# A change to a kernel

A Trainium2 kernel in raw Bass. Each change is traced through the code before it is run; then its result is given, and at the end why.

## The inputs

The reference program's inputs, by name, type and shape:

~~~text
x: float32 [4, 256, 512]
ctx_4096: float32 [4, 64, 512]
g_xattn: float32 [2]
g_ffn: float32 [2]
L0_xattn_Wq: float32 [512, 4096]
L0_xattn_bq: float32 [4096]
L0_xattn_Wkv: float32 [512, 2048]
L0_xattn_bkv: float32 [2048]
L0_xattn_Wo: float32 [4096, 512]
L0_xattn_bo: float32 [512]
L0_ffn_w_gate_up: float32 [2752, 512]
L0_ffn_w_down: float32 [512, 1376]
L1_xattn_Wq: float32 [512, 4096]
L1_xattn_Wk: float32 [512, 1024]
L1_xattn_Wv: float32 [512, 1024]
L1_xattn_Wo: float32 [4096, 512]
L1_xattn_q_norm_w: float32 [128]
L1_xattn_k_norm_w: float32 [128]
L1_ffn_base_W: float32 [512, 512]
L1_ffn_gate_W: float32 [28, 512]
L1_ffn_lora_A: float32 [28, 8, 512]
L1_ffn_lora_B: float32 [28, 512, 8]
~~~

## The kernel

This version passes the check below. Parts that the changes do not touch are left out, as marked.

~~~python
import math
import concourse.bass as bass
from concourse import mybir
from contextlib import ExitStack
F32 = mybir.dt.float32
F32R = mybir.dt.float32r
ALU = mybir.AluOpType
ACT = mybir.ActivationFunctionType
AX = mybir.AxisListType
PART = 128
BATCH, SEQ, HID = 4, 256, 512
CTX = 64
CH = HID // PART
NT = BATCH * SEQ // PART
HD = 128
NKV = 8
GH = 4
# ... lines 18 to 25 left out
KVW = CH * 2 * HD
CTX_SHIFT, SHIFT = 32, 48
QW = GH * HID
def f(ap):
    return ap.bitcast(F32)
def mm3(pe, out, w, m, start, stop):
    pe.matmul(out, w[1], m[0], start=start, stop=False)
    pe.matmul(out, w[0], m[1], start=False, stop=False)
    return pe.matmul(out, w[0], m[0], start=False, stop=stop)
def by_head(ap):
    return ap.rearrange("p (h n) -> p h n", h=GH)
# ... lines 37 to 43 left out
    def dve_stats(self, dve, c, t):
        k, m = self.k, NT * c + t
        dve.bn_stats(k.ln_st[:, t, :], k.x[:, t, :]).then_inc(self.stats, 1)
        dve.wait_ge(self.stats, m + 1)
        dve.bn_aggr(k.ln_mv[:, t, :], k.ln_st[:, t, :]).then_inc(self.mv, 1)
    def pool_rstd(self, pool, c, t):
        k, m = self.k, NT * c + t
        pool.wait_ge(self.mv, m + 1)
        pool.tensor_scalar(k.ln_rs[:, t:t + 1], k.ln_mv[:, t, 1:2], LN_EPS, float(HD) if c == 0 else 1.0, ALU.add, ALU.mult)
        pool.tensor_scalar(k.ln_nb[:, t:t + 1], k.ln_mv[:, t, 0:1], -1.0, None, ALU.mult).then_inc(self.ms, 1)
        pool.wait_ge(self.ms, 2 * m + 1)
        pool.tensor_tensor(k.ln_rs[:, t:t + 1], k.ln_rs[:, t:t + 1], k.minus_half[:, 0:1], ALU.pow).then_inc(self.ms, 1)
        pool.wait_ge(self.ms, 2 * m + 2)
        pool.tensor_tensor(k.ln_nb[:, t:t + 1], k.ln_nb[:, t:t + 1], k.ln_rs[:, t:t + 1], ALU.mult).then_inc(self.rstd, 1)
# ... lines 58 to 65 left out
    def pe_turn(self, pe, c, t, bank):
        k, m = self.k, NT * c + t
        pe.wait_ge(self.xn, m + 1)
        if m >= 2:
            pe.wait_ge(self.split, m - 1)
        for i in range(CH):
            last = pe.transpose(bank[:, i * PART:(i + 1) * PART], k.xn_tok[:, t % 2, i * PART:(i + 1) * PART], k.ident[:, :])
        last.then_inc(self.turned, 1)
    def act_hi(self, act, c, t, bank):
        k, m = self.k, NT * c + t
        act.wait_ge(self.turned, m + 1)
        act.activation(k.xnT[0][:, :, t * PART:(t + 1) * PART], bank.rearrange("p (c q) -> p c q", c=CH),
                       ACT.Copy).then_inc(self.hi_done, 1)
# ... lines 79 to 83 left out
def attn0_phase(nc, k, sem, ln):
    in_ctx, in_x, in_small, in_bo = sem("in_ctx"), [sem(f"in_x{t}") for t in range(4)], sem("in_small"), sem("in_bo")
    ident0, ident, gates, gbo_done, ctx_hi, ctx_lo, xn_one, bo_added = (
        sem(n) for n in ("ident0", "ident", "gates", "gbo", "ctx_hi", "ctx_lo", "xn_one", "bo_added"))
    kv_in, q_in, o_in, kv_hi, q_hi, o_hi, kv_lo, q_lo, o_lo, bias_in = (
        sem("a0_" + n) for n in ("kv_in", "q_in", "o_in", "kv_hi", "q_hi", "o_hi", "kv_lo", "q_lo", "o_lo", "bias_in"))
    q_row_set, q_shifted = sem("a0_q_row_set"), sem("a0_q_shifted")
    prep_full, prep_hi, prep_free, s_full, nb_ready, p_exp, p_rec, p_ready, pt_full, pt_hi, pt_lo, o_full, x_done = (
        sem("a0_" + n) for n in ("prep_full", "prep_hi", "prep_free", "s_full", "nb", "p_exp", "p_rec",
# ... lines 93 to 98 left out
    LAST_ORDER = sum(OWN_PREP.values(), [])
# ... lines 100 to 106 stand in the diff
    LAST = slice(HID - 1, HID)
    wq4, wo4 = [by_head(w[:, :]) for w in k.w_q0], [by_head(w[:, :]) for w in k.w_o0]
    wkv4 = [w[:, :].rearrange("p (c n) -> p c n", c=CH) for w in k.w_kv]
    ctx4 = [w[:, :].rearrange("p (c n) -> p c n", c=CH) for w in k.ctxT]
    raw_q4 = by_head(k.raw_q[:, :])
    s_bank, pt_bank, o_bank = [k.bank[3], k.bank[4]], k.bank[5], [k.bank[6], k.bank[7]]
# ... lines 113 to 116 left out
    def place(base, fill, nxt=True):
# ... lines 118 to 123 left out
    def steps_fills(s, nxt, first=False):
# ... lines 125 to 130 left out
    def late_tile(s, first):
        return LATE.get(s) if first else None
    def late_bank(s):
        return o_bank[s % 2]
# ... lines 135 to 138 left out
    def head_bank(t):
# ... lines 140 to 145 stand in the diff
        n = width[kind] // CONV[kind]
# ... lines 147 to 177 left out
    def gpsimd(pool):
        def hi_piece(kind, i):
            s = piece(kind, i)
            return pool.tensor_copy(wts[kind][0][:, s], raw[kind][:, s]).then_inc(hi_of[kind], 1)
        def lo_piece(kind, g, i):
            s = piece(kind, i)
            pool.wait_ge(hi_of[kind], CONV[kind] * g + i + 1)
            pool.tensor_tensor(wts[kind][1][:, s], raw[kind][:, s], f(wts[kind][0][:, s]), ALU.subtract).then_inc(lo_of[kind], 1)
        def next_ready(g, t):
            if t == 0:
                pool.wait_ge(q_in, 16 * g + 16)
            elif 3 <= t < 6:
                pool.wait_ge(q_shifted, CONV["q"] * g + t - 2)
            elif t == 6:
                pool.wait_ge(q_shifted, CONV["q"] * g + GH)
# ... lines 193 to 196 left out
        def next_split(g, t):
            if t == 0:
# ... lines 199 to 208 stand in the diff
                    hi_piece("o", h)
                for h in range(1, GH):
                    lo_piece("o", g, h)
        def split_kv(g, used):
            pool.wait_ge(kv_in, 16 * g + 16)
            pool.wait_ge(prep_free, used)
            pool.tensor_tensor(k.bias[:, :], k.raw_kv[:, KVW:KVW + GH + 2], k.zeros[:, :], ALU.add).then_inc(bias_in, 1)
            for i in range(CONV["kv"]):
                hi_piece("kv", i)
            for i in range(CONV["kv"]):
                lo_piece("kv", g, i)
        def p_scale(g, t):
            pool.wait_ge(p_rec, NT * g + t + 1)
# ... lines 222 to 246 stand in the diff
                if nxt:
# ... lines 248 to 251 left out
                elif t == 2:
# ... lines 253 to 261 stand in the diff
        pool.wait_ge(ident0, 1)
        pool.affine_select(out=k.ident[:, :], in_=k.ident[:, :], compare_op=ALU.not_equal, fill=1.0,
                           base=0, pattern=[[-1, PART]], channel_multiplier=1).then_inc(ident, 1)
        pool.wait_ge(ctx_lo, 1)
# ... lines 266 to 273 stand in the diff
            lo_piece("o", 0, i)
# ... lines 275 to 279 left out
    def vector(dve):
        def head_kv_lo(i):
            p = piece("kv", i)
            dve.wait_ge(kv_hi, i + 1)
            dve.tensor_tensor(k.w_kv[1][:, p], k.raw_kv[:, p], f(k.w_kv[0][:, p]), ALU.subtract).then_inc(kv_lo, 1)
# ... lines 285 to 293 left out
        def head_q_lo(h):
            p = piece("q", h)
            dve.wait_ge(q_hi, h + 1)
            dve.tensor_tensor(k.w_q0[1][:, p], k.raw_q[:, p], f(k.w_q0[0][:, p]), ALU.subtract).then_inc(q_lo, 1)
        def prep(base, fill, nxt=True):
# ... lines 299 to 326 left out
        def body(g, nxt):
            base, first = HEAD + FILLS * g, isinstance(g, int) and g == 0
            for s in range(NT + 3):
                n = NT * g + s
                if s >= 4:
                    x_add(g, s - 4)
                    if not nxt and s - 4 <= LN_TILES:
                        dve.wait_ge(x_done, n - 3)
# ... lines 335 to 342 left out
                for fill in fills:
                    prep(base, fill, nxt)
# ... lines 345 to 351 stand in the diff
                if late_tile(s, first):
# ... lines 353 to 366 left out
        dve.wait_ge(kv_in, 16)
        bias_copy(dve).then_inc(bias_in, 1)
# ... lines 369 to 373 left out
        for h in range(2):
            head_q_lo(h)
# ... lines 376 to 393 stand in the diff
            body(g, True)
        body(NKV - 1, False)
        ln.dve_lo(dve, 1, LN_TILES, ln_bank(LN_TILES))
    def scalar(act):
        def prep(base, fill, nxt=True):
# ... lines 399 to 413 left out
        def q_shift(g, h):
# ... lines 415 to 417 left out
            act.activation(raw_q4[:, h, 0:HID - 1], raw_q4[:, h, 0:HID - 1], ACT.Identity,
                           bias=k.q_last[:, h:h + 1]).then_inc(q_shifted, 1)
        def body(g, nxt):
# ... lines 421 to 435 stand in the diff
                        last = act.activation(k.p0[:, s % 4, h * CTX:(h + 1) * CTX],
# ... lines 437 to 442 stand in the diff
                    q_shift(g + 1, s - 3)
# ... lines 444 to 447 left out
        def head_hi(kind, i):
            p = piece(kind, i)
            act.activation(wts[kind][0][:, p], raw[kind][:, p], ACT.Copy).then_inc(hi_of[kind], 1)
# ... lines 451 to 469 left out
        for t in range(EARLY):
# ... lines 471 to 473 left out
            prep(None, HEAD_WK[t + 2])
# ... lines 475 to 480 stand in the diff
        act.wait_ge(in_bo, 16)
        act.activation(k.gbo[:, :], k.bo[:, :], ACT.Copy, scale=k.gate[:, 0:1]).then_inc(gbo_done, 1)
# ... lines 483 to 485 left out
    def tensor(pe):
        def prep(base, fill, g, nxt=True):
            (at, bank), kind = place(base, fill, nxt), fill[0]
            if not (isinstance(at, int) and at < 3):
                pe.wait_ge(prep_free, at - 2)
# ... lines 491 to 520 left out
        def body(g, first, nxt):
            base = HEAD + FILLS * g
            for s in range(NT + 3):
# ... lines 524 to 526 left out
                if s < NT:
                    if s == 0:
                        pe.wait_ge(prep_free, base - 1)
# ... lines 530 to 534 left out
                    for c in range(CH):
# ... lines 536 to 548 stand in the diff
                    t = s - 3
                    pe.wait_ge(pt_lo, n - 2)
                    if t == 0:
                        pe.wait_ge(prep_free, place(base, ("vw", 3, 0), nxt)[0] + 1)
                    if t == 4:
                        pe.wait_ge(prep_free, place(base, ("vw", 3, 1), nxt)[0] + 1)
                    if not (first and t < 2):
                        pe.wait_ge(x_done, n - 4)
                    if late_tile(s - 1, first):
                        pe.wait_ge(ln.split, late_tile(s - 1, first) + 1)
                    for hp in range(2):
# ... lines 560 to 568 stand in the diff
                    ln.pe_turn(pe, 1, s - 6, ln_bank(s - 6))
# ... lines 570 to 574 left out
        prep(None, HEAD_WK[1], 0)
# ... lines 576 to 581 stand in the diff
            body(g, False, True)
# ... lines 583 to 620 left out
    def w_lo(eng, n):
        raw, hi, lo = chunk(n)
        eng.wait_ge(k.gu_whi, n + 1)
        eng.tensor_tensor(lo, raw, f(hi), ALU.subtract).then_inc(k.gu_wlo, 1)
# ... lines 625 to 630 left out
    h_hi, h_lo, o_full, x_done = sem("f0_h_hi"), sem("f0_h_lo"), sem("f0_o_full"), k.f0_x_done
# ... lines 632 to 642 left out
    def ln_tiles(n):
        if 0 <= n < 3:
            return 1, 5 + n, o_bank[n]
        if IC + 1 <= n < IC + 5:
            return 2, n - IC - 1, o_bank[n - IC - 1]
        return None
# ... lines 649 to 773 left out
    def split_kv(dve):
        dve.wait_ge(k.a1_in["kv"], 16)
        dve.tensor_copy(k.w_kv[0][:, :], raw["kv"]).then_inc(k.a1_kv_whi, 2)
        dve.wait_ge(k.a1_kv_whi, 2)
        dve.tensor_tensor(k.w_kv[1][:, :], raw["kv"], f(k.w_kv[0][:, :]), ALU.subtract).then_inc(k.a1_kv_wlo, 2)
# ... lines 779 to 792 left out
    k.pT = [sb(scope, "pT1_hi", [3, 2, GH, PART], F32R), sb(scope, "pT1_lo", [2, 2, GH, PART], F32R)]
    k.oT = pair(scope, "oT1", [2, GH, PART])
    k.q_raw, k.k_raw = sb(scope, "q_raw", [2, GH * HD]), sb(scope, "k_raw", [3, HD])
    k.p1 = sb(scope, "p1", [2, GH, SEQ + CTX])
    k.dump, k.rk = sb(scope, "dump", [2 * GH + 3, HD]), small(scope, "rk", [3])
    k.ssq, k.rq, k.mx, k.nb, k.rs, k.rinv = (small(scope, n, [2 * GH]) for n in ("ssq", "rq", "mx", "nb", "rs", "rinv"))
def attn1_phase(nc, k, sem, ln):
# ... lines 800 to 803 left out
    kv_full, kv_hi, kv_split, cx_full, cx_hi, cx_split = sems("kv_full", "kv_hi", "kv_split", "cx_full", "cx_hi", "cx_split")
    q_full, q_copied, pv_full, pv_hi, pv_split, d_full, x_added = sems(
        "q_full", "q_copied", "pv_full", "pv_hi", "pv_split", "d_full", "x_added")
    t_full, t_hi, t_split, kt_full, kt_hi, kt_split, qt_full, qt_hi, qt_split = sems(
        "t_full", "t_hi", "t_split", "kt_full", "kt_hi", "kt_split", "qt_full", "qt_hi", "qt_split")
    ssk_ready, rk_ms, rk_ready, k_scaled, ssq_ready, rq_ms, rq_ready = sems(
        "ssk", "rk_ms", "rk", "k_scaled", "ssq", "rq_ms", "rq")
    kc_copied = sem("a1_kc_copied")
    s_full, mx_ready, nb_ready, exp_done, rinv_ready, p_scaled, stats_set, p_scaled_pool = sems(
        "s_full", "mx", "nb", "exp", "rinv", "p_scaled", "stats_set", "p_scaled_pool")
    CONV = {"kv": 2, "q": 4, "o": 4}
    KEYS, UNITS = SEQ + CTX, NKV * BATCH
    bx, by = k.bank[4:6], k.bank[6:8]
    halves = (slice(0, 64), slice(64, PART))
    PAIRS = [(0, 0), (0, 1), (1, 0), (1, 1)]
    ctx4 = [w[:, :].rearrange("p (c n) -> p c n", c=CH) for w in k.ctxT]
# ... lines 820 to 823 left out
    cols = {"kv": CH * 2 * HD, "q": CH * GH * HD, "o": GH * HID}
# ... lines 825 to 833 stand in the diff
    def x_bank(b, kind, j=0, alone=False):
# ... lines 835 to 839 left out
    def ln_tiles(n):
        if not isinstance(n, int):
            return []
        return {1: [(2, 6), (2, 7)], UNITS - 2: [(3, 0), (3, 1)], UNITS - 1: [(3, 2), (3, 3)]}.get(n, [])
# ... lines 844 to 873 left out
    ffn1 = Ffn1(k, sem, ln, free={"kv": kv_wlo, "q": q_wlo, "exp": exp_done, "scores": s_full, "w_kv": kv_full,
                                  "turned": t_split, "x": x_added, "whi": kv_whi}, conv=CONV, units=UNITS)
# ... lines 876 to 880 left out
        for kind in ("kv", "q", "o"):
# ... lines 882 to 885 left out
        def p_scale(n, j):
            tile, hp = PAIRS[j]
            p = k.p1[:, tile, 2 * hp:2 * hp + 2, :]
            pool.wait_ge(rinv_ready, 4 * n + j + 1)
            pool.tensor_tensor(p, p, k.rinv[:, stat(j)].unsqueeze(2).to_broadcast([PART, 2, KEYS]),
                               ALU.mult).then_inc(p_scaled_pool, 1)
# ... lines 892 to 913 left out
    def vector(dve):
        def w_lo(kind, g, i):
            src, hi, lo = weights(kind, g, i)
            dve.wait_ge(whi[kind], CONV[kind] * g + i + 1)
            dve.tensor_tensor(lo, src, f(hi), ALU.subtract).then_inc(wlo[kind], 1)
        def t_lo(u, b, j):
# ... lines 920 to 925 left out
            else:
                for i in range(2):
                    last = dve.tensor_tensor(shared(k.pT[0], tile, 1 - i, i), two(bank[halves[i], 0:SEQ]),
                                             f(shared(k.pT[0], tile, i, i)), ALU.subtract)
# ... lines 930 to 941 stand in the diff
# ... lines 942 to 947 left out
        def q_lo(n, b, tile, alone=False):
            dve.wait_ge(qt_hi, 2 * n + tile + 1)
            dve.tensor_tensor(k.qT[1][:, tile, :, :], by_head(x_bank(b, "q", tile, alone)),
                              f(k.qT[0][:, tile, :, :]), ALU.subtract).then_inc(qt_split, 1)
        def row_max(n, j):
            dve.wait_ge(s_full, 4 * n + j + 1)
            dve.tensor_reduce(k.mx[:, stat(j)], s_pair(j), AX.X, ALU.max).then_inc(mx_ready, 1)
            if j == 0:
                dve.wait_ge(rq_ready, n + 1)
            dve.wait_ge(mx_ready, 4 * n + j + 1)
            dve.scalar_tensor_tensor(out=k.nb[:, stat(j)], in0=k.mx[:, stat(j)], scalar=-1.0, in1=k.rq[:, stat(j)],
                                     op0=ALU.mult, op1=ALU.mult).then_inc(nb_ready, 1)
        def scale_p(n, j):
# ... lines 961 to 966 left out
            for hh in range(2):
                p = k.p1[:, tile, 2 * hp + hh, :]
                last = dve.tensor_scalar(p, p, k.rinv[:, 2 * j + hh:2 * j + hh + 1], None, ALU.mult)
# ... lines 970 to 976 stand in the diff
            if b % 2 == 0:
                dve.wait_ge(kc_copied, 2 * g + b // 2 + 1)
            for i in range(3 if b % 2 == 0 else 2):
# ... lines 980 to 991 stand in the diff
            for b in range(BATCH):
                n, prev = BATCH * g + b, not (first and b == 0)
                u, conv = n - 1, pieces(g, b)
                if prev:
                    for tile in ln_tiles(u)[1:]:
# ... lines 997 to 1002 stand in the diff
# ... lines 1003 to 1007 left out
                if prev and b == 0:
                    w_lo("q", g, CONV["q"] - 1)
# ... lines 1010 to 1025 stand in the diff
                dve.wait_ge(kt_hi, n + 1)
# ... lines 1027 to 1037 left out
                if conv:
# ... lines 1039 to 1058 stand in the diff
                    x_add(u, b, 0)
                for c in conv[4:5]:
                    w_lo(*c)
# ... lines 1062 to 1069 stand in the diff
                    ln.dve_stats(dve, 3, 2 * b - 2)
# ... lines 1071 to 1074 left out
        def tail(n):
            u = n - 1
# ... lines 1077 to 1083 stand in the diff
            t_lo(u, 0, 4)
# ... lines 1085 to 1105 left out
            for s in range(3, NT):
# ... lines 1107 to 1114 stand in the diff
            ffn1.dve_out(dve, NT - 2)
# ... lines 1116 to 1120 left out
    def scalar(act):
        def t_evac(u, b, j):
            tile, kt = divmod(j, 3)
# ... lines 1124 to 1127 left out
            else:
                for i in range(2):
                    last = act.activation(shared(k.pT[0], tile, i, i), two(bank[halves[i], 0:SEQ]), ACT.Copy)
# ... lines 1131 to 1140 stand in the diff
        def exps(n, j):
            tile, hp = PAIRS[j]
            act.wait_ge(nb_ready, 4 * n + j + 1)
            for hh in range(2):
                i = 2 * j + hh
                last = act.activation(k.p1[:, tile, 2 * hp + hh, :], s_pair(j)[:, hh, :], ACT.Exp,
                                      bias=k.nb[:, i:i + 1], scale=k.rq[:, i:i + 1], accum_out=k.rs[:, i:i + 1])
            last.then_inc(exp_done, 1)
        def w_hi(kind, g, i):
            src, hi, _ = weights(kind, g, i)
            act.wait_ge(arrived[kind], 16 * g + 16)
            act.activation(hi, src, ACT.Copy).then_inc(whi[kind], 1)
# ... lines 1153 to 1168 stand in the diff
                n, prev = BATCH * g + b, not (first and b == 0)
                u, conv = n - 1, pieces(g, b)
# ... lines 1171 to 1180 left out
                if b == 1 and not first:
# ... lines 1182 to 1188 stand in the diff
                if b % 2 == 0:
                    for at in (slice(0, CTX), slice(KEYS, KEYS + CTX)):
# ... lines 1191 to 1204 stand in the diff
                    pv_evac(u, b, 1)
# ... lines 1206 to 1218 left out
        def tail(n):
# ... lines 1220 to 1239 left out
            ln.act_hi(act, 3, 5, ffn1.ln_bank(5))
# ... lines 1241 to 1249 stand in the diff
        loop(act, body, tail)
    def tensor(pe):
        def turn(u, b, j, late=False):
            tile, kt = divmod(j, 3)
# ... lines 1254 to 1274 left out
        def p_v(u, b, tile):
# ... lines 1276 to 1300 stand in the diff
            pe.wait_ge(q_copied, 2 * n + tile + 1)
            for h in range(GH):
                last = pe.transpose(x_bank(b, "q", tile, alone)[:, h * PART:(h + 1) * PART],
                                    k.q_raw[:, tile, h * HD:(h + 1) * HD], k.ident[:, :])
            last.then_inc(qt_full, 1)
        def scores(n, b, j):
            tile, hp = PAIRS[j]
# ... lines 1308 to 1314 left out
            last.then_inc(s_full, 1)
# ... lines 1316 to 1322 stand in the diff
                last.then_inc(kv_full, 1)
        def kv_proj(g, b, prev, deep):
            u = BATCH * g + b - 1
            if b == 0:
                pe.wait_ge(kv_wlo, CONV["kv"] * (g + 1))
            if not prev:
# ... lines 1329 to 1337 stand in the diff
                ln.pe_turn(pe, *late[1], ln_bank(b - 1, 1))
# ... lines 1339 to 1341 left out
        def body(g, first, nxt):
            for b in range(BATCH):
                n, prev = BATCH * g + b, not (first and b == 0)
                u, deep = n - 1, not (first and b < 2)
                late = ln_tiles(n)
# ... lines 1347 to 1362 stand in the diff
                    if b % 2 == 0:
                        pe.wait_ge(kv_split, n + 1)
# ... lines 1365 to 1369 left out
                    pe.wait_ge(cx_split, 2 * g + b // 2 + 1)
# ... lines 1371 to 1377 stand in the diff
                nk = 3 if b % 2 == 0 else 2
                for i in range(nk):
                    last = pe.transpose(x_bank(b, "k")[:, i * PART:(i + 1) * PART], k.k_raw[:, i, :], k.ident[:, :])
# ... lines 1381 to 1403 stand in the diff
                        pe.wait_ge(o_wlo, CONV["o"] * (g + 1))
# ... lines 1405 to 1418 left out
        def tail(n):
# ... lines 1420 to 1446 left out
            for s in range(3, NT):
                if s == 4:
# ... lines 1449 to 1457 stand in the diff
            ffn1.pe_low_rank(pe, NT - 2)
# ... lines 1459 to 1461 left out
def ffn1_loads(k, sem):
    k.f1_in = {"kv": k.a1_in["kv"], "q": k.a1_in["q"], "o": sem("f1_in_o")}
    def load(sp, kind):
        done = k.f1_in[kind]
        if kind == "kv":
            sp.dma_start(k.raw_kv[:, 0:CH * (LR + NEXP)], k.d["w_ag"]).then_inc(done, 16)
# ... lines 1468 to 1495 left out
        self.k, self.ln, self.free, self.conv, self.units = k, ln, free, conv, units
# ... lines 1497 to 1533 left out
    def dve_top(self, dve, s):
        k, u = self.k, s % 2
        logits = k.ag[:, u, LR:LR + NEXP]
        dve.wait_ge(self.ag_out, s + 1)
        self.link(dve, dve.max(k.top[u], logits))
        dve.tensor_scalar(k.gap[u], k.top[u][:, 1:2], k.top[u][:, 0:1], None, ALU.subtract).then_inc(self.t_gap, 1)
        self.link(dve, dve.max_index(k.idx[u], k.top[u], logits))
        self.link(dve, dve.tensor_copy(k.idxf[u], k.idx[u][:, 0:2]))
# ... lines 1542 to 1567 left out
    def act_ag(self, act, s):
        k = self.k
        act.wait_ge(self.ag_full, s + 1)
        if s >= 2:
            act.wait_ge(self.hg_done, s - 1)
        act.activation(k.ag[:, s % 2, :], self.ag_bank[:, 0:256], ACT.Copy).then_inc(self.ag_out, 1)
# ... lines 1574 to 1582 left out
    def pe_ag(self, pe, s):
        k = self.k
        tok = slice(s * PART, (s + 1) * PART)
        if s == 0:
            pe.wait_ge(self.pad, 1)
            pe.wait_ge(self.free["kv"], self.conv["kv"] * (NKV + 1))
            pe.wait_ge(self.free["exp"], 4 * self.units - 1)
        else:
            pe.wait_ge(self.ag_out, s)
        pe.wait_ge(self.ln.split, 3 * NT + s + 1)
        for c in range(CH):
            last = mm3(pe, self.ag_bank[:, 0:256], [w[:, c, tok] for w in k.xnT], [w[:, c, :] for w in k.w_ag],
                       c == 0, c == CH - 1)
        last.then_inc(self.ag_full, 1)
# ... lines 1597 to 1641 left out
        k.xnT = pair(stack, "xnT", [CH, BATCH * SEQ])
        k.ident = sb(stack, "ident", [PART])
        k.minus_half = small(stack, "minus_half", [16])
        k.gate_raw, k.gate = small(stack, "gate_raw", [4]), small(stack, "gate", [4])
        k.normw, k.qkw = small(stack, "normw", [2]), small(stack, "qkw", [1])
        k.raw_q, k.raw_o = sb(stack, "raw_q", [GH * HID]), sb(stack, "raw_o", [GH * HID])
        k.raw_kv = sb(stack, "raw_kv", [CH * 2 * HD + GH + 2])
        k.psum = stack.enter_context(nc.psum_tensor("psum", [PART, 8 * 512], F32))
        k.bank = [k.psum[:, n * 512:(n + 1) * 512] for n in range(8)]
# ... lines 1651 to 1656 left out
        ln = LayerNorm(k, sem)
# ... lines 1658 to 1757 left out
~~~

## The check

Each version is built for the chip and then run in the instruction-level simulator with its race detector on. The run must end, and the outputs must be finite and agree with the reference within bounds. A version can fail by a data race, a semaphore race, a deadlock, NaN or inf, wrong values, a read of memory that it has not written, or a refusal by the build. The simulator fills memory that was never written with NaN and refuses most reads of bytes that still belong to an earlier tile.

## Change 1, to the kernel above

~~~diff
--- before.py
+++ after.py
@@ -100,7 +100,7 @@
     FILLS, OWN = len(ORDER), len(LAST_ORDER)
     HEAD = FILLS - OWN
     LN_TILES = 4
-    EARLY, LATE = 6, {4: 6, 5: 7}
+    EARLY, LATE = 5, {3: 5, 4: 6, 5: 7}
     HEAD_WK = [("wk", 2 * c + hp) for hp in range(2) for c in range(CH)]
     HEAD_ORDER = [("kv", 0), ("kv", 1)] + HEAD_WK + [("vw", 0, 0)]
     CONV = {"kv": 2, "q": 4, "o": 4}
@@ -140,6 +140,8 @@
         return (s_bank + o_bank)[t % 4]
     def ln_bank(t):
         return k.bank[t % 2]
+    def pt_half(t):
+        return pt_bank[:, 256 * (t % 2):256 * (t % 2) + 256]
     def spread(stat):
         return stat.unsqueeze(2).to_broadcast([PART, GH, CTX])
     def piece(kind, i):
@@ -199,10 +201,9 @@
                 q_last_row(pool).then_inc(q_row_set, 1)
             elif 3 <= t < 7:
                 hi_piece("q", t - 3)
+                lo_piece("q", g, t - 3)
                 if t == 6:
                     hi_piece("o", 0)
-                lo_piece("q", g, t - 3)
-                if t == 6:
                     lo_piece("o", g, 0)
             elif t == 7:
                 for h in range(1, GH):
@@ -222,25 +223,27 @@
             p = by_head(k.p0[:, t % 4, :])
             pool.tensor_tensor(p, p, spread(k.rinv0[:, t % 4, :]), ALU.mult).then_inc(p_ready, 1)
         def first_body():
+            p_scale(0, 0)
             pool.wait_ge(q_in, 32)
-            p_scale(0, 0)
             q_last_row(pool).then_inc(q_row_set, 1)
-            pool.wait_ge(kv_in, 32)
-            pool.wait_ge(prep_free, 2)
-            pool.tensor_tensor(k.bias[:, :], k.raw_kv[:, KVW:KVW + GH + 2], k.zeros[:, :], ALU.add).then_inc(bias_in, 1)
-            for i in range(CONV["kv"]):
-                hi_piece("kv", i)
+            ln.pool_rstd(pool, 0, LATE[3])
             p_scale(0, 1)
-            for i in range(CONV["kv"]):
-                lo_piece("kv", 1, i)
+            split_kv(1, 2)
             p_scale(0, 2)
             ln.pool_rstd(pool, 0, LATE[4])
-            ln.pool_rstd(pool, 0, LATE[5])
             for t in range(3, NT):
                 next_ready(1, t)
                 p_scale(0, t)
+                if t == 3:
+                    ln.pool_rstd(pool, 0, LATE[5])
                 next_split(1, t)
+        def output_bias(t):
+            pool.wait_ge(x_done, NT * (NKV - 2) + t + 1)
+            pool.tensor_tensor(k.x[:, t, :], k.x[:, t, :], k.gbo[:, :], ALU.add).then_inc(bo_added, 1)
         def body(g, nxt):
+            if not nxt:
+                for t in range(6):
+                    output_bias(t)
             if nxt:
                 split_kv(g + 1, HEAD + FILLS * (g - 1) + ORDER.index(("kv", 1)) + 1)
             for t in range(NT):
@@ -253,9 +256,8 @@
                     k.ffn0_w_lo(pool, 0)
                 elif t >= 3:
                     ln.pool_rstd(pool, 1, t - 3)
-                if not nxt:
-                    pool.wait_ge(x_done, NT * (NKV - 1))
-                    pool.tensor_tensor(k.x[:, t, :], k.x[:, t, :], k.gbo[:, :], ALU.add).then_inc(bo_added, 1)
+                if not nxt and t < 2:
+                    output_bias(t + 6)
         pool.memset(k.ident[:, :], 0.0).then_inc(ident0, 1)
         pool.memset(k.minus_half[:, :], -0.5)
         pool.memset(k.zeros[:, :], 0.0)
@@ -266,8 +268,6 @@
         pool.memset(k.xn_tok[:, :, LAST], SCALE).then_inc(xn_one, 1)
         for t in range(EARLY):
             ln.pool_rstd(pool, 0, t)
-            if t in (1, 2):
-                lo_piece("q", 0, t + 1)
         pool.wait_ge(o_in, 16)
         for i in range(CONV["o"]):
             hi_piece("o", i)
@@ -345,7 +345,7 @@
                 if 2 <= s < NT + 2:
                     t = s - 2
                     dve.wait_ge(pt_hi, n - 1)
-                    dve.tensor_tensor(k.pT0[1][:, t % 2, :], pt_bank[:, 0:256], f(k.pT0[0][:, t % 2, :]),
+                    dve.tensor_tensor(k.pT0[1][:, t % 2, :], pt_half(t), f(k.pT0[0][:, t % 2, :]),
                                       ALU.subtract).then_inc(pt_lo, 1)
                 if late_tile(s + 2, first):
                     stats(late_tile(s + 2, first))
@@ -376,18 +376,21 @@
         prep(None, ("kv", 0))
         stats(0)
         stats(1)
+        head_q_lo(2)
         prep(None, ("kv", 1))
-        dve.wait_ge(in_small, 32)
-        dve.scalar_tensor_tensor(out=k.qkw[:, :], in0=k.normw[:, 0:1], scalar=float(HD) ** 0.5, in1=k.normw[:, 1:2],
-                                 op0=ALU.mult, op1=ALU.mult)
         prep(None, HEAD_WK[0])
         stats(2)
         prep(None, HEAD_WK[1])
+        head_q_lo(3)
         for t in range(EARLY):
             if t + 3 < EARLY:
                 stats(t + 3)
             ln.dve_lo(dve, 0, t, head_bank(t))
             prep(None, HEAD_WK[t + 2])
+        prep(None, HEAD_WK[EARLY + 2])
+        dve.wait_ge(in_small, 32)
+        dve.scalar_tensor_tensor(out=k.qkw[:, :], in0=k.normw[:, 0:1], scalar=float(HD) ** 0.5, in1=k.normw[:, 1:2],
+                                 op0=ALU.mult, op1=ALU.mult)
         prep(None, ("vw", 0, 0))
         body(0, True)
         with dve.Fori(1, NKV - 1) as g:
@@ -421,15 +424,13 @@
             base, first = HEAD + FILLS * g, isinstance(g, int) and g == 0
             for s in range(NT + 3):
                 n = NT * g + s
-                if late_tile(s - 1, first):
-                    ln.act_hi(act, 0, late_tile(s - 1, first), late_bank(s - 1))
                 for fill in steps_fills(s, nxt, first):
                     if fill[0] == "kv" and fill[1] == 0:
                         act.wait_ge(bias_in, g + 2)
                     prep(base, fill, nxt)
                 if 2 <= s < NT + 2:
                     act.wait_ge(pt_full, n - 1)
-                    act.activation(k.pT0[0][:, s % 2, :], pt_bank[:, 0:256], ACT.Copy).then_inc(pt_hi, 1)
+                    act.activation(k.pT0[0][:, s % 2, :], pt_half(s), ACT.Copy).then_inc(pt_hi, 1)
                 if s < NT:
                     act.wait_ge(nb_ready, n + 1)
                     for h in range(GH):
@@ -437,6 +438,8 @@
                                               s_bank[s % 2][:, h * CTX:(h + 1) * CTX], ACT.Exp,
                                               bias=k.nb0[:, s % 2, h:h + 1], accum_out=k.sum0[:, s % 2, h:h + 1])
                     last.then_inc(p_exp, 1)
+                if late_tile(s, first):
+                    ln.act_hi(act, 0, late_tile(s, first), late_bank(s))
                 if late_tile(s + 1, first):
                     ln.act_norm(act, 0, late_tile(s + 1, first))
                 if nxt and 3 <= s < 3 + GH:
@@ -475,6 +478,7 @@
             if t == 3:
                 act.wait_ge(in_small, 32)
                 act.activation(k.gate[:, :], k.gate_raw[:, :], ACT.Tanh).then_inc(gates, 1)
+        prep(None, HEAD_WK[EARLY + 2])
         prep(None, ("vw", 0, 0))
         body(0, True)
         act.wait_ge(gates, 1)
@@ -536,13 +540,17 @@
                         last = mm3(pe, S, [w[:, c, s * PART:(s + 1) * PART] for w in k.xnT],
                                    [w[:, c, b, :, :] for w in k.WK], c == 0, c == CH - 1)
                     last.then_inc(s_full, 1)
+                if late_tile(s, first):
+                    if s > 3:
+                        pe.wait_ge(x_done, s - 3)
+                    ln.pe_turn(pe, 0, late_tile(s, first), late_bank(s))
                 if 2 <= s < NT + 2:
                     t = s - 2
                     pe.wait_ge(p_ready, n - 1)
-                    if not (first and t == 0):
-                        pe.wait_ge(pt_lo, n - 2)
+                    if not (first and t < 2):
+                        pe.wait_ge(pt_lo, n - 3)
                     for hp in range(2):
-                        last = pe.transpose(pt_bank[:, hp * PART:(hp + 1) * PART],
+                        last = pe.transpose(pt_half(t)[:, hp * PART:(hp + 1) * PART],
                                             k.p0[:, t % 4, hp * PART:(hp + 1) * PART], k.ident[:, :])
                     last.then_inc(pt_full, 1)
                 if s >= 3:
@@ -560,9 +568,6 @@
                         last = mm3(pe, o_bank[t % 2], [w[:, t % 2, hp * PART:(hp + 1) * PART] for w in k.pT0],
                                    [w[:, hp, t // 2, :] for w in k.VW], hp == 0, hp == 1)
                     last.then_inc(o_full, 1)
-                if late_tile(s, first):
-                    pe.wait_ge(x_done, s - 3)
-                    ln.pe_turn(pe, 0, late_tile(s, first), late_bank(s))
                 if not nxt and s in (6, 7):
                     pe.wait_ge(prep_free, base + OWN + s - 8)
                 if not nxt and s >= 6:
@@ -576,6 +581,7 @@
         for t in range(EARLY):
             ln.pe_turn(pe, 0, t, head_bank(t))
             prep(None, HEAD_WK[t + 2], 0)
+        prep(None, HEAD_WK[EARLY + 2], 0)
         prep(None, ("vw", 0, 0), 0)
         body(0, True, True)
         with pe.Fori(1, NKV - 1) as g:
@@ -825,9 +831,11 @@
     raw = {"kv": k.raw_kv, "q": k.raw_q, "o": k.raw_o}
     arrived = k.a1_in
     whi, wlo = {"kv": kv_whi, "q": q_whi, "o": o_whi}, {"kv": kv_wlo, "q": q_wlo, "o": o_wlo}
-    def y_bank(b, kind, j=0, alone=False):
-        if alone and kind == "q":
+    def y_bank(n, b, kind, j=0):
+        if isinstance(n, int) and n == 0 and kind == "q":
             return by[j]
+        if isinstance(n, int) and n == 1 and j == 0 and kind in ("q", "pv"):
+            return by[1] if kind == "q" else by[0]
         order = ["kv"] + (["cx"] if b % 2 == 0 else []) + ["pv0", "q0", "q1", "pv1", "d0", "d1"]
         name = kind if kind in ("kv", "cx") else f"{kind}{j}"
         return by[((0, 8, 15, 23)[b] + order.index(name)) % 2]
@@ -930,12 +938,12 @@
             last.then_inc(t_split, 1)
         def pv_lo(u, b, tile):
             dve.wait_ge(pv_hi, 2 * u + tile + 1)
-            dve.tensor_tensor(k.oT[1][:, tile, :, :], by_head(y_bank(b, "pv", tile)), f(k.oT[0][:, tile, :, :]),
+            dve.tensor_tensor(k.oT[1][:, tile, :, :], by_head(y_bank(u + 1, b, "pv", tile)), f(k.oT[0][:, tile, :, :]),
                               ALU.subtract).then_inc(pv_split, 1)
         def x_add(u, b, j):
             t = 2 * ((b - 1) % BATCH) + j
             dve.wait_ge(d_full, 2 * u + j + 1)
-            dve.scalar_tensor_tensor(out=k.x[:, t, :], in0=y_bank(b, "d", j)[:, :], scalar=k.gate[:, 1:2],
+            dve.scalar_tensor_tensor(out=k.x[:, t, :], in0=y_bank(u + 1, b, "d", j)[:, :], scalar=k.gate[:, 1:2],
                                      in1=k.x[:, t, :], op0=ALU.mult, op1=ALU.add).then_inc(x_added, 1)
         def q_squares(n, tile):
             dve.wait_ge(q_copied, 2 * n + tile + 1)
@@ -970,7 +978,7 @@
             last.then_inc(p_scaled, 1)
         def v_lo(g, b):
             dve.wait_ge(kv_hi, BATCH * g + b + 1)
-            bank = y_bank(b, "kv")[:, :].rearrange("p (t n) -> p t n", t=2)
+            bank = y_bank(None, b, "kv")[:, :].rearrange("p (t n) -> p t n", t=2)
             dve.tensor_tensor(k.v[1][:, b, 0:2, :], bank[:, :, HD:2 * HD], f(k.v[0][:, b, 0:2, :]),
                               ALU.subtract).then_inc(kv_split, 1)
         def k_squares(g, b):
@@ -980,12 +988,17 @@
                 last = dve.tensor_tensor_reduce(k.dump[:, 2 * GH + i, :], k.k_raw[:, i, :], k.k_raw[:, i, :], 1.0, 0.0,
                                                 ALU.mult, ALU.add, k.ssk[:, i:i + 1])
             last.then_inc(ssk_ready, 1)
+        def scale_k(n, b):
+            dve.wait_ge(rk_ready, n + 1)
+            for i in range(3 if b % 2 == 0 else 2):
+                last = dve.tensor_scalar(k.k_raw[:, i, :], k.k_raw[:, i, :], k.rk[:, i:i + 1], None, ALU.mult)
+            last.then_inc(k_scaled, 1)
         def cx_lo(g, b):
             dve.wait_ge(cx_hi, 2 * g + b // 2 + 1)
             for i in range(2):
                 for half in (slice(0, 64), slice(64, PART)):
                     last = dve.tensor_tensor(k.v[1][half, b + i, 2, :],
-                                             y_bank(b, "cx")[64 * i:64 * i + 64, HD:2 * HD],
+                                             y_bank(None, b, "cx")[64 * i:64 * i + 64, HD:2 * HD],
                                              f(k.v[0][64 * i:64 * i + 64, b + i, 2, :]), ALU.subtract)
             last.then_inc(cx_split, 1)
         def body(g, first, nxt):
@@ -997,6 +1010,8 @@
                         ln.dve_lo(dve, *tile, ln_bank(b - 1, 1))
                 if b % 2 == 0:
                     v_lo(g, b)
+                if first and b == 1:
+                    scale_k(n, b)
                 if prev:
                     t_lo(u, b, 2)
                 if b % 2 == 1 and not (first and b == 1):
@@ -1010,16 +1025,10 @@
                 if prev:
                     t_lo(u, b, 3)
                     t_lo(u, b, 4)
-                dve.wait_ge(rk_ready, n + 1)
-                nk = 3 if b % 2 == 0 else 2
-                for i in range(nk):
-                    last = dve.tensor_scalar(k.k_raw[:, i, :], k.k_raw[:, i, :], k.rk[:, i:i + 1], None, ALU.mult)
-                last.then_inc(k_scaled, 1)
+                if not (first and b == 1):
+                    scale_k(n, b)
                 if prev:
                     pv_lo(u, b, 0)
-                if not prev:
-                    ln.dve_stats(dve, 2, 6)
-                    ln.dve_stats(dve, 2, 7)
                 if conv:
                     w_lo(*conv[0])
                 q_squares(n, 0)
@@ -1039,20 +1048,27 @@
                     w_lo(*conv[1])
                 if not prev:
                     q_lo(n, b, 0, True)
+                    ln.dve_stats(dve, 2, 6)
                 q_squares(n, 1)
+                if not prev:
+                    ln.dve_stats(dve, 2, 7)
                 if prev:
                     q_lo(n, b, 0)
                 for c in conv[2:4]:
                     w_lo(*c)
                 if prev:
                     pv_lo(u, b, 1)
-                q_lo(n, b, 1, not prev)
+                if prev:
+                    q_lo(n, b, 1)
                 row_max(n, 0)
                 row_max(n, 1)
+                if not prev:
+                    q_lo(n, b, 1, True)
                 scale_p(n, 0)
                 scale_p(n, 1)
                 row_max(n, 2)
                 if not prev:
+                    row_max(n, 3)
                     v_lo(g, 1)
                     k_squares(g, 1)
                 if prev:
@@ -1062,8 +1078,12 @@
                 scale_p(n, 2)
                 if prev:
                     x_add(u, b, 1)
+                if not nxt:
+                    for c in conv[5:6]:
+                        w_lo(*c)
                 t_lo(n, b, 0)
-                row_max(n, 3)
+                if prev:
+                    row_max(n, 3)
                 t_lo(n, b, 1)
                 if not nxt and b in (1, 2):
                     dve.wait_ge(x_added, 2 * u + 2)
@@ -1077,7 +1097,6 @@
             ffn1.dve_iota(dve)
             ffn1.dve_top(dve, 0)
             ln.dve_lo(dve, *ln_tiles(u)[1], ln_bank(BATCH - 1, 1))
-            w_lo("q", NKV, CONV["q"] - 1)
             t_lo(u, 0, 2)
             pv_lo(u, 0, 0)
             t_lo(u, 0, 3)
@@ -1107,8 +1126,11 @@
                 if s in (4, 5):
                     ln.dve_lo(dve, 3, s + 2, ffn1.ln_bank(s + 2))
                 ffn1.dve_hgT(dve, s - 1)
-                ffn1.dve_top(dve, s)
+                if s < NT - 1:
+                    ffn1.dve_top(dve, s)
                 ffn1.dve_gates(dve, s)
+                if s == NT - 2:
+                    ffn1.dve_top(dve, NT - 1)
                 if s < NT - 1:
                     ffn1.dve_out(dve, s - 1)
             ffn1.dve_hgT(dve, NT - 1)
@@ -1131,10 +1153,10 @@
             last.then_inc(t_hi, 1)
         def pv_evac(u, b, tile):
             act.wait_ge(pv_full, 2 * u + tile + 1)
-            act.activation(k.oT[0][:, tile, :, :], by_head(y_bank(b, "pv", tile)), ACT.Copy).then_inc(pv_hi, 1)
-        def q_copy(n, b, tile, alone=False):
+            act.activation(k.oT[0][:, tile, :, :], by_head(y_bank(u + 1, b, "pv", tile)), ACT.Copy).then_inc(pv_hi, 1)
+        def q_copy(n, b, tile):
             act.wait_ge(q_full, 2 * n + tile + 1)
-            act.activation(k.q_raw[:, tile, :], y_bank(b, "q", tile, alone)[:, :], ACT.Copy).then_inc(q_copied, 1)
+            act.activation(k.q_raw[:, tile, :], y_bank(n, b, "q", tile)[:, :], ACT.Copy).then_inc(q_copied, 1)
         def q_hi(n, b, tile, alone=False):
             act.wait_ge(qt_full, 2 * n + tile + 1)
             act.activation(k.qT[0][:, tile, :, :], by_head(x_bank(b, "q", tile, alone)), ACT.Copy).then_inc(qt_hi, 1)
@@ -1153,16 +1175,16 @@
         def kv_evac(g, b):
             n = BATCH * g + b
             act.wait_ge(kv_full, n + 1)
-            bank = y_bank(b, "kv")[:, :].rearrange("p (t n) -> p t n", t=2)
+            bank = y_bank(None, b, "kv")[:, :].rearrange("p (t n) -> p t n", t=2)
             act.activation(k.k_raw[:, 0:2, :], bank[:, :, 0:HD], ACT.Copy)
             act.activation(k.v[0][:, b, 0:2, :], bank[:, :, HD:2 * HD], ACT.Copy).then_inc(kv_hi, 1)
             if b % 2 == 0:
                 act.wait_ge(cx_full, 2 * g + b // 2 + 1)
-                act.activation(k.k_raw[:, 2, :], y_bank(b, "cx")[:, 0:HD], ACT.Copy).then_inc(kc_copied, 1)
+                act.activation(k.k_raw[:, 2, :], y_bank(None, b, "cx")[:, 0:HD], ACT.Copy).then_inc(kc_copied, 1)
                 for i in range(2):
                     for half in (slice(0, 64), slice(64, PART)):
                         last = act.activation(k.v[0][half, b + i, 2, :],
-                                              y_bank(b, "cx")[64 * i:64 * i + 64, HD:2 * HD], ACT.Copy)
+                                              y_bank(None, b, "cx")[64 * i:64 * i + 64, HD:2 * HD], ACT.Copy)
                 last.then_inc(cx_hi, 1)
         def body(g, first, nxt):
             for b in range(BATCH):
@@ -1182,7 +1204,7 @@
                     act.wait_ge(d_full, 2 * u)
                 if conv:
                     w_hi(*conv[0])
-                q_copy(n, b, 0, not prev)
+                q_copy(n, b, 0)
                 act.wait_ge(kt_full, n + 1)
                 bank = x_bank(b, "k")
                 last = act.activation(k.kT[0][:, b, CTX:KEYS], bank[:, 0:SEQ], ACT.Copy, scale=k.qkw[:, 0:1])
@@ -1191,14 +1213,17 @@
                         last = act.activation(k.kT[0][:, b:b + 2, at], two(bank[:, SEQ:SEQ + 2 * CTX]),
                                               ACT.Copy, scale=k.qkw[:, 0:1])
                 last.then_inc(kt_hi, 1)
+                if not prev:
+                    q_hi(n, b, 0, True)
                 if prev:
                     t_evac(u, b, 5)
                 if conv:
                     w_hi(*conv[1])
                 for late in ln_tiles(n):
                     ln.act_norm(act, *late)
-                q_copy(n, b, 1, not prev)
-                q_hi(n, b, 0, not prev)
+                q_copy(n, b, 1)
+                if prev:
+                    q_hi(n, b, 0)
                 for c in conv[2:4]:
                     w_hi(*c)
                 if prev:
@@ -1241,9 +1266,12 @@
             for s in range(3, NT):
                 if s in (4, 5):
                     ln.act_hi(act, 3, s + 2, ffn1.ln_bank(s + 2))
-                ffn1.act_ag(act, s)
+                if s < NT - 1:
+                    ffn1.act_ag(act, s)
                 ffn1.act_hgT(act, s - 1)
                 ffn1.act_exp(act, s)
+                if s == NT - 2:
+                    ffn1.act_ag(act, NT - 1)
                 if s == 3:
                     ln.act_norm(act, 3, 7)
             ffn1.act_hgT(act, NT - 1)
@@ -1276,25 +1304,25 @@
             pb = (b - 1) % BATCH
             pe.wait_ge(t_split, 6 * u + 3 * tile + 2)
             for kt in range(2):
-                mm3(pe, y_bank(b, "pv", tile)[:, :], [w[:, pb, kt, :] for w in k.v],
+                mm3(pe, y_bank(u + 1, b, "pv", tile)[:, :], [w[:, pb, kt, :] for w in k.v],
                     [w[:, kt, tile, :, :] for w in k.pT], kt == 0, False)
             pe.wait_ge(t_split, 6 * u + 3 * tile + 3)
             for w in (k.v[1], k.v[0]):
-                last = pe.matmul(y_bank(b, "pv", tile)[:, :], w[:, pb, 2, :], k.pT[0][:, 2, tile, :, :],
+                last = pe.matmul(y_bank(u + 1, b, "pv", tile)[:, :], w[:, pb, 2, :], k.pT[0][:, 2, tile, :, :],
                                  start=False, stop=w is k.v[0])
             last.then_inc(pv_full, 1)
         def out(u, b, j):
             pe.wait_ge(pv_split, 2 * u + j + 1)
             for h in range(GH):
-                last = mm3(pe, y_bank(b, "d", j)[:, :], [w[:, j, h, :] for w in k.oT],
+                last = mm3(pe, y_bank(u + 1, b, "d", j)[:, :], [w[:, j, h, :] for w in k.oT],
                            [w[:, h, :] for w in k.w_o], h == 0, h == GH - 1)
             last.then_inc(d_full, 1)
-        def q_proj(g, b, tile, alone=False):
-            t = 2 * b + tile
+        def q_proj(g, b, tile):
+            n, t = BATCH * g + b, 2 * b + tile
             for c in range(CH):
                 if b == 0 and tile == 0:
                     pe.wait_ge(q_wlo, CONV["q"] * g + c + 1)
-                last = mm3(pe, y_bank(b, "q", tile, alone)[:, :], [w[:, c, t * PART:(t + 1) * PART] for w in k.xnT],
+                last = mm3(pe, y_bank(n, b, "q", tile)[:, :], [w[:, c, t * PART:(t + 1) * PART] for w in k.xnT],
                            [w[:, c, :] for w in k.w_q], c == 0, c == CH - 1)
             last.then_inc(q_full, 1)
         def q_turn(n, b, tile, alone=False):
@@ -1316,7 +1344,7 @@
         def kv_half(b, tile):
             t = 2 * b + tile
             for c in range(CH):
-                last = mm3(pe, y_bank(b, "kv")[:, tile * 256:tile * 256 + 256],
+                last = mm3(pe, y_bank(None, b, "kv")[:, tile * 256:tile * 256 + 256],
                            [w[:, c, t * PART:(t + 1) * PART] for w in k.xnT],
                            [w[:, c, :] for w in w_kv3], c == 0, c == CH - 1)
             if tile == 1:
@@ -1329,9 +1357,11 @@
                 pe.wait_ge(k.f0_x_done, NT - 1)
             if deep:
                 pe.wait_ge(x_added, 2 * (u - 1) + 1)
+            late = ln_tiles(u)
+            if prev and not late and b % 2 == 1:
+                turn(u, b, 2)
             kv_half(b, 0)
-            late = ln_tiles(u)
-            if prev and not late:
+            if prev and not late and b % 2 == 0:
                 turn(u, b, 2)
             if prev and late:
                 pe.wait_ge(t_split, 6 * u + 2)
@@ -1347,16 +1377,16 @@
                 if not (first and b == 1):
                     kv_proj(g, b, prev, deep)
                 else:
-                    pe.wait_ge(kv_split, n + 1)
                     q_proj(g, b, 0)
                     turn(u, b, 2)
+                    pe.wait_ge(kv_split, n + 1)
                 if deep:
                     pe.wait_ge(x_added, 2 * (u - 1) + 2)
                 if not prev:
                     pe.wait_ge(k.f0_x_done, NT)
                 if b % 2 == 0:
                     for c in range(CH):
-                        last = mm3(pe, y_bank(b, "cx")[:, 0:256], [w[:, c, b * CTX:(b + 2) * CTX] for w in ctx4],
+                        last = mm3(pe, y_bank(None, b, "cx")[:, 0:256], [w[:, c, b * CTX:(b + 2) * CTX] for w in ctx4],
                                    [w[:, c, :] for w in w_kv3], c == 0, c == CH - 1)
                     last.then_inc(cx_full, 1)
                 if prev:
@@ -1371,7 +1401,7 @@
                 elif not (first and b == 1):
                     pe.wait_ge(kv_split, n + 1)
                 if not (first and b == 1):
-                    q_proj(g, b, 0, not prev)
+                    q_proj(g, b, 0)
                 if prev:
                     pe.wait_ge(t_split, 6 * u + 4)
                 pe.wait_ge(k_scaled, n + 1)
@@ -1381,23 +1411,27 @@
                 last.then_inc(kt_full, 1)
                 if prev:
                     turn(u, b, 5)
-                    pe.wait_ge(pv_split, 2 * u + 1)
+                    if first and b == 1:
+                        pe.wait_ge(q_copied, 2 * n + 1)
+                    else:
+                        pe.wait_ge(pv_split, 2 * u + 1)
                     q_proj(g, b, 1)
                     pe.wait_ge(kt_split, n + 1)
+                    q_turn(n, b, 0)
+                    if first and b == 1:
+                        pe.wait_ge(pv_split, 2 * u + 1)
+                    p_v(u, b, 1)
+                    q_turn(n, b, 1)
                 else:
+                    q_turn(n, b, 0, True)
                     pe.wait_ge(cx_split, 1)
-                    q_proj(g, b, 1, True)
-                q_turn(n, b, 0, not prev)
-                if prev:
-                    p_v(u, b, 1)
-                else:
+                    q_proj(g, b, 1)
                     pe.wait_ge(kt_split, n + 1)
-                q_turn(n, b, 1, not prev)
-                if not prev:
                     pe.wait_ge(ln.split, 2 * NT + 6)
                 scores(n, b, 0)
                 scores(n, b, 1)
                 if not prev:
+                    q_turn(n, b, 1, True)
                     kv_half(1, 0)
                 if prev:
                     if b == 1:
@@ -1449,9 +1483,12 @@
                     pe.wait_ge(x_added, 2 * n)
                 if s in (4, 5):
                     ln.pe_turn(pe, 3, s + 2, ffn1.ln_bank(s + 2))
-                ffn1.pe_ag(pe, s)
+                if s < NT - 1:
+                    ffn1.pe_ag(pe, s)
                 ffn1.pe_hgT(pe, s - 1)
                 ffn1.pe_base(pe, s)
+                if s == NT - 2:
+                    ffn1.pe_ag(pe, NT - 1)
                 if s < NT - 1:
                     ffn1.pe_low_rank(pe, s - 1)
             ffn1.pe_hgT(pe, NT - 1)
~~~

### Trace

1. The hunks, in order.
- `EARLY, LATE = 5, {3: 5, ...}`: LayerNorm tile 5 moves from the head to step 3 of group 0.
- `pt_half`: columns 0:256 or 256:512 of bank 5, by tile parity.
- Pool: `q`/`o` split order, `first_body`, `output_bias` (k.x, `x_done`, `bo_added`), and `lo_piece("q", 0, 2..3)` removed.
- DVE: `pt_half`, `head_q_lo(2)`/`(3)`, `HEAD_WK[EARLY + 2]`, and `qkw` later.
- ACT: `pt_half`, `act_hi` of the late tile moved to the end of its own step, one added prep.
- PE: late turn before the P transposes, `pt_lo` wait reduced from n - 2 to n - 3, one added prep.
- attn1: `y_bank(n, b, kind, j)` with special cases for n = 0 and n = 1; `scale_k`; reordered `q_lo`, `row_max`, `q_turn`, `q_hi`, `turn`; last `w_lo("q", ...)` moved into the body.
- ffn1: `ag` and `top` of tile 7 moved to s = 6.

2. Head preps. `HEAD_WK` has 8 entries. Entries 0 and 1 come first, the loop t = 0..4 does 2..6, and `HEAD_WK[EARLY + 2]` is entry 7. DVE, ACT and PE each gain it before `("vw", 0, 0)`, so the `prep_full`, `prep_hi` and `prep_free` sequence stays the same.

3. Does anyone lose q lo pieces 2 and 3? DVE now issues all four, in order 0, 1, 2, 3, and each waits `q_hi` h + 1. `HEAD_WK[4]` is the first to use heads 2 and 3, and both pieces stand before the loop that reaches it. `q_lo` now has one incrementing engine in the head, which is simpler than before. Where ACT issues q hi 2 and 3 is left out.

4. Late tile 5, bank. `late_bank(3)` is `o_bank[1]`, bank 7. Its head user is tile 3 (`head_bank(3)`). `pe_turn` waits `split` >= m - 1 = 4, so tile 3 has been read by DVE before tile 5 is turned there. The missing `x_done` wait at s = 3 is thus harmless, since no attention output has yet used the bank.
At s = 4, tile 6 goes to bank 6 after `x_done` >= 1. Output tile 1 then goes to bank 7 after `ln.split` >= 6 from `late_tile(s - 1)`. At s = 5, tile 7 goes to bank 7 after `x_done` >= 2, and output tile 2 waits `split` >= 7. At s = 6, output tile 3 waits `split` >= 8. All closed. Scores 5, 6 and 7 read xnT tiles whose splits PE has by then waited on at s = 4, 5 and 6.

5. Can the late tiles deadlock? Tile 5: `stats` at DVE step 1; Pool `pool_rstd(0, 5)` after `p_scale(0, 0)`; `act_norm` at ACT step 2; turn at PE step 3; `act_hi` at ACT step 3 after exp(3). Tile 6: stats at DVE step 2, rstd after `p_scale(0, 2)`, norm at ACT step 3. Tile 7: stats at DVE step 3, rstd after `p_scale(0, 3)`, norm at ACT step 4.
`next_ready(1, 3)` waits `q_shifted` >= 5. ACT gives it at s = 3 after `act_norm` of tile 6, whose rstd is already behind it on Pool. For tiles 6 and 7 `act_hi` used to stand one step later on ACT, so their DVE reader is released no later than before. No cycle shows.

6. `output_bias(t)` waits `x_done` >= 48 + t + 1, the add of group 6 to tile t. The old wait was for 56. Tiles 0..5 run first, then 6 and 7 after `p_scale` of tiles 0 and 1, so `bo_added` still counts tiles in order. The group 6 adds of tiles 0..5 fall at DVE steps 4..9 and need no Pool work of group 7. Different tiles of k.x are disjoint. The wait for `gbo_done` and that of `x_add` on `bo_added` stand in left-out lines; the printed order of increments matches a per-tile wait.

7. `pt_half`. PE at step s transposes tile n - 2 into half (n - 2) % 2 after `pt_lo` >= n - 3, so tile n - 4, the last user of that half, has been read. ACT uses `pt_half(s)`, equal to `pt_half(s - 2)`, and DVE `pt_half(t)`. For s = 2 and 3 of group 0 nothing older exists; at s = 4 the wait is `pt_lo` >= 1. Across a group, the first tile has n = 8g + 2 and waits `pt_lo` >= 8g - 1; parity continues because 8 is even. No bytes are shared without a wait.
pT0[0] slot s % 2: ACT overwrites tile n - 4 only after `pt_full` of tile n - 2. PE has issued output n - 4 at an earlier step, ahead of these transposes. The skill page on the TensorEngine has MATMULs start and complete in program order, so that is closed.

8. Is the bank itself shared? Both halves lie in bank 5 (256 fp32 = 1 KiB of 2 KiB). Tile n - 3 may still be read by ACT or DVE while PE writes tile n - 2, unless `p_ready` n - 1 implies that read has ended. `p_ready` follows `p_rec`, whose DVE position relative to the `pt_lo` instruction is left out. The Trainium skill's PSUM page says a TensorE write beside an ACT or DVE read in one bank and quadrant collides on the chip even at different columns. The printed lines do not close this at bank level; they close it only by bytes. It stays the main open risk.

9. `y_bank` in unit 1. q0 goes to by[1] and pv0 to by[0]; the table gives kv by[0], q1 by[1], pv1 by[0], d0 by[1], d1 by[0]. by[1] last held q1 of unit 0, released by `q_turn` waiting `q_copied` 2. pv0 over kv follows `kv_split` 2. q1 over q0 waits `q_copied` >= 3. pv1 over pv0 waits `pv_split` >= 1. d0 over q1 follows `q_turn(1)`, which waits `q_copied` 4. d1 over pv1 follows `pv_split` 2 in `out`. Readers pass `u + 1`, so `pv_evac` and `pv_lo` for u = 0 agree with PE. Unit 0: q0 in by[0] after `kv_split` 1, q1 in by[1] after `cx_split` 1. Closed.

10. Unit 0 order. PE: kt transposes, `q_turn` 0, q_proj 1, `kt_split`, scores 0 and 1, `q_turn` 1. `q_turn` 0 also preceded the `kt_split` wait before the change, so its bank is apart from the k bank. ACT's `q_hi(0)` follows `kt_hi`. DVE's `q_lo` 0 needs only that, and `q_lo` 1 comes after row_max 0 and 1, whose scores precede `q_turn` 1 on PE. `q_squares` 1 precedes row_max 0, which waits `rq_ready`. No cycle among printed lines.

11. `scale_k` at the start of unit 1 needs `rk_ready` 2, fed by `k_squares(g, 1)` in unit 0. `conv[5:6]` needs its `w_hi`; `pieces` and the ACT site are left out.

12. ffn1: `pe_ag(7)` waits `ag_out` >= 7, given by `act_ag(6)` earlier in s = 6. `act_ag(7)` waits `hg_done` >= 6, tile 5 work, so slot 1 is free. `ln.split` >= 32 comes from s = 5. Both engines put tile 7 after `pe_base(6)` and `act_exp(6)`, and DVE after `gates(6)`. Closed.

13. Weighing. Semaphore counts, bank rotation and engine orders close wherever lines are printed. The riskiest new access is the PE transpose into `pt_half(t)`. By bytes, `pe.wait_ge(pt_lo, n - 3)` and the disjoint halves close it; by bank it rests on left-out DVE order. The forecast leans to a pass, and a bank conflict on bank 5 would be the first failure otherwise.

Verdict before the run: it passes the check (chance of passing: 60 in 100).

### Result

The version failed with a data race.

~~~text
PsumBankConflict: PSUM bank conflict (core 0): PE WRITE(psum) and the earlier DVE READ(psum) both use PSUM bank 5, partitions 0-31, and nothing orders them: the earlier instruction is DVE instruction #55 and engine PE is only synchronized with DVE instructions through #52.
Prior Instruction I-1043 : DVE TensorTensor wait:S[a0_pt_hi]>=1 out=[dt.float32r@pT0_lo_set:[[512, 128], [1, 256]]] in=[dt.float32@psum_set+2560:[[4096, 128], [1, 256]], dt.float32@pT0_hi_set:[[512, 128], [1, 256]]] op=AluOpType.subtract  update:S[a0_pt_lo]++1
Current Instruction I-6463 :  PE Matmult wait:S[a0_p_ready]>=2 out=[dt.float32@psum_set+2816:[[4096, 128], [1, 128]]] in=[dt.float32@ident_set:[[128, 128], [1, 128]], dt.float32@p0_set+256:[[1024, 128], [1, 128]]] start_tensor_calc=True stop_tensor_calc=True is_transpose=True tile_size=(128, 128) tile_position=(0, 0) 
~~~

## Trying a fix

Step 8 found this open: at s = 3 of group 0, `p_ready` >= 2, PE writes +2816, the upper half of bank 5, while DVE `pt_lo` update 1 reads +2560. Restoring `pt_lo` >= n - 2, also for t = 1, orders the whole bank; `pt_half` stays.

~~~diff
--- before.py
+++ after.py
@@ -548,6 +548,6 @@
                     t = s - 2
                     pe.wait_ge(p_ready, n - 1)
-                    if not (first and t < 2):
-                        pe.wait_ge(pt_lo, n - 3)
+                    if not (first and t == 0):
+                        pe.wait_ge(pt_lo, n - 2)
                     for hp in range(2):
                         last = pe.transpose(pt_half(t)[:, hp * PART:(hp + 1) * PART],
~~~

Before each P transpose, PE now waits for DVE's read of the preceding tile; that read follows ACT's `pt_hi`, so both readers have left bank 5. The counted read belongs to DVE step s - 1 and needs only older transposes, and PE already makes this wait later in the step, so no cycle is added. The risk is a second fault in the many hunks behind the first one, such as `x_bank` use in attn1, whose body is left out. Chance of passing: 72 in 100.

The patched version passed the check.

The pass confirms the missing order at bank 5; the patched version was not run on a chip. It cures the fault and gives up the overlap of one tile's P transposes with DVE's read of the tile before; `pt_half` stays, without that use. "Before each P transpose" excepts group 0's tile 0. "DVE step s - 1" and "later in the step" fail at s = 2 of later groups: that read is in the preceding group's step 9, and PE has already waited for it in that group's step 10, under `if s >= 3:`.

## Why change 1 failed

The Trainium skill's PSUM page gives the rule: PSUM is guarded by bank and quadrant, not by address. `pt_half` separates bytes, not banks. Before the change `pe.wait_ge(pt_lo, n - 2)` stood ahead of the transposes of each tile but the first, so DVE had left bank 5. On a chip the fault does harm if the accesses overlap: that page measured such a pair at disjoint columns as `PSUM_COLLISION`, with mostly wrong data read.

The trace in hindsight. Step 8 reached the right bank, engines and rule, then left the question open, and step 13 turned an unclosed access into a lean towards a pass. Step 7 had closed the sharing with "No bytes are shared without a wait", which is not the rule for PSUM, though its arithmetic for the bytes holds.

The hope in step 8 was that `p_ready` might imply the earlier read. Printed lines speak against it. `p_ready` for tile 1 needs the exp of ACT step 1, while `pt_hi` for tile 0 is given by `act.activation(k.pT0[0][:, s % 2, :], pt_half(s), ACT.Copy)` at ACT step 2. DVE's read comes after that, so the data chain of tile 1 does not pass through it. Among the printed lines, only the removed `pe.wait_ge(pt_lo, n - 2)` led from that read to PE ahead of this transpose. The `pt_lo` wait under `if s >= 3:` stands after the transposes. From t = 4 on in group 0, and from t = 1 on in later groups, `pt_lo` >= n - 3 still left out the read of the preceding tile, so the same exposure is likely there; the patched version orders those tiles too.

To carry over. When a PSUM bank is split into two halves so that a wait on another engine's read can be relaxed, check that each TensorE write is still ordered, before or after, against every ACT or DVE access to the same bank and quadrant, because disjoint columns do not count.
